# Order of the scalar engine's last evacuations in a DLRM tower kernel (embedding pick and gather, pairwise dots, three dense layers)

A Trainium2 kernel in raw Bass, reviewed for correctness before it was run.

## The reference

~~~python
import numpy as np
import jax
import jax.numpy as jnp
def _softmax(x, axis=-1):
    return jax.nn.softmax(x, axis=axis)
def _gelu(x):
    return jax.nn.gelu(x, approximate=True)
def _silu(x):
    return jax.nn.silu(x)
def _sigmoid(x):
    return jax.nn.sigmoid(x)
def _layernorm(x, axis=-1, eps=1e-05):
    m = jnp.mean(x, axis=axis, keepdims=True)
    v = jnp.var(x, axis=axis, keepdims=True)
    return (x - m) / jnp.sqrt(v + eps)
def _scatter_add(tgt, idx, src, axis=0):
    return tgt.at[idx].add(src)
def _segment_sum(src, seg, n):
    return jax.ops.segment_sum(src, seg, n)
kernel_name = 'mk_dlrm_tower_d1_rec_r8_de08eb'
def setup_inputs(seed: int=0):
    np.random.seed(seed)
    _w = jnp.asarray
    def _rec_inputs():
        import jax
        import jax.numpy as jnp
        _tk = jax.random.key(seed)
        dense_ctx = jax.random.normal(jax.random.fold_in(_tk, 190), (512, 16), jnp.float32)
        ids = jnp.stack([jax.random.randint(jax.random.fold_in(_tk, 200 + f), (512,), 0, v, jnp.int32) for f, v in enumerate([1000, 1250, 1250, 125000, 12500, 1000, 12500, 12500, 12500, 12500, 1250, 1000, 1000, 1000, 1250, 12500, 1250, 1250, 1250, 12500, 12500, 1000, 1000, 1000, 1250, 1250, 1000, 1000, 1000, 1250, 1250, 1250])], axis=1)
        tbl_0 = 0.05 * jax.random.normal(jax.random.fold_in(_tk, 500 + 0), (1000, 128), jnp.float32)
        tbl_1 = 0.05 * jax.random.normal(jax.random.fold_in(_tk, 500 + 1), (1250, 128), jnp.float32)
        tbl_2 = 0.05 * jax.random.normal(jax.random.fold_in(_tk, 500 + 2), (1250, 128), jnp.float32)
        tbl_3 = 0.05 * jax.random.normal(jax.random.fold_in(_tk, 500 + 3), (125000, 128), jnp.float32)
        tbl_4 = 0.05 * jax.random.normal(jax.random.fold_in(_tk, 500 + 4), (12500, 128), jnp.float32)
        tbl_5 = 0.05 * jax.random.normal(jax.random.fold_in(_tk, 500 + 5), (1000, 128), jnp.float32)
        tbl_6 = 0.05 * jax.random.normal(jax.random.fold_in(_tk, 500 + 6), (12500, 128), jnp.float32)
        tbl_7 = 0.05 * jax.random.normal(jax.random.fold_in(_tk, 500 + 7), (12500, 128), jnp.float32)
        tbl_8 = 0.05 * jax.random.normal(jax.random.fold_in(_tk, 500 + 8), (12500, 128), jnp.float32)
        tbl_9 = 0.05 * jax.random.normal(jax.random.fold_in(_tk, 500 + 9), (12500, 128), jnp.float32)
        tbl_10 = 0.05 * jax.random.normal(jax.random.fold_in(_tk, 500 + 10), (1250, 128), jnp.float32)
        tbl_11 = 0.05 * jax.random.normal(jax.random.fold_in(_tk, 500 + 11), (1000, 128), jnp.float32)
        tbl_12 = 0.05 * jax.random.normal(jax.random.fold_in(_tk, 500 + 12), (1000, 128), jnp.float32)
        tbl_13 = 0.05 * jax.random.normal(jax.random.fold_in(_tk, 500 + 13), (1000, 128), jnp.float32)
        tbl_14 = 0.05 * jax.random.normal(jax.random.fold_in(_tk, 500 + 14), (1250, 128), jnp.float32)
        tbl_15 = 0.05 * jax.random.normal(jax.random.fold_in(_tk, 500 + 15), (12500, 128), jnp.float32)
        tbl_16 = 0.05 * jax.random.normal(jax.random.fold_in(_tk, 500 + 16), (1250, 128), jnp.float32)
        tbl_17 = 0.05 * jax.random.normal(jax.random.fold_in(_tk, 500 + 17), (1250, 128), jnp.float32)
        tbl_18 = 0.05 * jax.random.normal(jax.random.fold_in(_tk, 500 + 18), (1250, 128), jnp.float32)
        tbl_19 = 0.05 * jax.random.normal(jax.random.fold_in(_tk, 500 + 19), (12500, 128), jnp.float32)
        tbl_20 = 0.05 * jax.random.normal(jax.random.fold_in(_tk, 500 + 20), (12500, 128), jnp.float32)
        tbl_21 = 0.05 * jax.random.normal(jax.random.fold_in(_tk, 500 + 21), (1000, 128), jnp.float32)
        tbl_22 = 0.05 * jax.random.normal(jax.random.fold_in(_tk, 500 + 22), (1000, 128), jnp.float32)
        tbl_23 = 0.05 * jax.random.normal(jax.random.fold_in(_tk, 500 + 23), (1000, 128), jnp.float32)
        tbl_24 = 0.05 * jax.random.normal(jax.random.fold_in(_tk, 500 + 24), (1250, 128), jnp.float32)
        tbl_25 = 0.05 * jax.random.normal(jax.random.fold_in(_tk, 500 + 25), (1250, 128), jnp.float32)
        tbl_26 = 0.05 * jax.random.normal(jax.random.fold_in(_tk, 500 + 26), (1000, 128), jnp.float32)
        tbl_27 = 0.05 * jax.random.normal(jax.random.fold_in(_tk, 500 + 27), (1000, 128), jnp.float32)
        tbl_28 = 0.05 * jax.random.normal(jax.random.fold_in(_tk, 500 + 28), (1000, 128), jnp.float32)
        tbl_29 = 0.05 * jax.random.normal(jax.random.fold_in(_tk, 500 + 29), (1250, 128), jnp.float32)
        tbl_30 = 0.05 * jax.random.normal(jax.random.fold_in(_tk, 500 + 30), (1250, 128), jnp.float32)
        tbl_31 = 0.05 * jax.random.normal(jax.random.fold_in(_tk, 500 + 31), (1250, 128), jnp.float32)
        _rk = jax.random.fold_in(_tk, 7)
        W_top1 = 0.0441942 * jax.random.normal(jax.random.fold_in(_tk, 801), (512, 512), jnp.float32)
        W_top2 = 0.0441942 * jax.random.normal(jax.random.fold_in(_tk, 802), (512, 256), jnp.float32)
        W_top3 = 0.0625 * jax.random.normal(jax.random.fold_in(_tk, 803), (256, 1), jnp.float32)
        b_top1 = jnp.zeros((512,), jnp.float32)
        b_top2 = jnp.zeros((256,), jnp.float32)
        return (dense_ctx, ids, tbl_0, tbl_1, tbl_2, tbl_3, tbl_4, tbl_5, tbl_6, tbl_7, tbl_8, tbl_9, tbl_10, tbl_11, tbl_12, tbl_13, tbl_14, tbl_15, tbl_16, tbl_17, tbl_18, tbl_19, tbl_20, tbl_21, tbl_22, tbl_23, tbl_24, tbl_25, tbl_26, tbl_27, tbl_28, tbl_29, tbl_30, tbl_31, W_top1, b_top1, W_top2, b_top2, W_top3)
    dense_ctx, ids, tbl_0, tbl_1, tbl_2, tbl_3, tbl_4, tbl_5, tbl_6, tbl_7, tbl_8, tbl_9, tbl_10, tbl_11, tbl_12, tbl_13, tbl_14, tbl_15, tbl_16, tbl_17, tbl_18, tbl_19, tbl_20, tbl_21, tbl_22, tbl_23, tbl_24, tbl_25, tbl_26, tbl_27, tbl_28, tbl_29, tbl_30, tbl_31, W_top1, b_top1, W_top2, b_top2, W_top3 = _rec_inputs()
    def _L0_rec_setup():
        import jax, jax.numpy as jnp
        import numpy as np
        N_FEATS = 32
        EMBED_D = 128
        BATCH = 2048
        SELF_INTERACTION = False
        key = jax.random.key(seed)
        x = jax.random.normal(key, (BATCH, N_FEATS, EMBED_D), dtype=jnp.float32)
        return {'x': x}
    _L0_rec_all = _L0_rec_setup()
    _L0_rec_in = {k: v for k, v in _L0_rec_all.items() if k in ()}
    del _L0_rec_all
    return {'dense_ctx': dense_ctx, 'ids': ids, 'tbl_0': tbl_0, 'tbl_1': tbl_1, 'tbl_2': tbl_2, 'tbl_3': tbl_3, 'tbl_4': tbl_4, 'tbl_5': tbl_5, 'tbl_6': tbl_6, 'tbl_7': tbl_7, 'tbl_8': tbl_8, 'tbl_9': tbl_9, 'tbl_10': tbl_10, 'tbl_11': tbl_11, 'tbl_12': tbl_12, 'tbl_13': tbl_13, 'tbl_14': tbl_14, 'tbl_15': tbl_15, 'tbl_16': tbl_16, 'tbl_17': tbl_17, 'tbl_18': tbl_18, 'tbl_19': tbl_19, 'tbl_20': tbl_20, 'tbl_21': tbl_21, 'tbl_22': tbl_22, 'tbl_23': tbl_23, 'tbl_24': tbl_24, 'tbl_25': tbl_25, 'tbl_26': tbl_26, 'tbl_27': tbl_27, 'tbl_28': tbl_28, 'tbl_29': tbl_29, 'tbl_30': tbl_30, 'tbl_31': tbl_31, 'W_top1': W_top1, 'b_top1': b_top1, 'W_top2': W_top2, 'b_top2': b_top2, 'W_top3': W_top3}
def reference(dense_ctx, ids, tbl_0, tbl_1, tbl_2, tbl_3, tbl_4, tbl_5, tbl_6, tbl_7, tbl_8, tbl_9, tbl_10, tbl_11, tbl_12, tbl_13, tbl_14, tbl_15, tbl_16, tbl_17, tbl_18, tbl_19, tbl_20, tbl_21, tbl_22, tbl_23, tbl_24, tbl_25, tbl_26, tbl_27, tbl_28, tbl_29, tbl_30, tbl_31, W_top1, b_top1, W_top2, b_top2, W_top3):
    import jax
    import jax.numpy as jnp
    def _L0_rec_ref(x):
        import jax, jax.numpy as jnp
        import numpy as np
        N_FEATS = 32
        EMBED_D = 128
        BATCH = 2048
        SELF_INTERACTION = False
        B, N, D = x.shape
        dot = jnp.einsum('bnd,bmd->bnm', x, x)
        k = 0 if SELF_INTERACTION else 1
        iu, ju = jnp.triu_indices(N, k=k)
        flat = dot[:, iu, ju]
        return flat
    e = jnp.stack([tbl_0[ids[:, 0]], tbl_1[ids[:, 1]], tbl_2[ids[:, 2]], tbl_3[ids[:, 3]], tbl_4[ids[:, 4]], tbl_5[ids[:, 5]], tbl_6[ids[:, 6]], tbl_7[ids[:, 7]], tbl_8[ids[:, 8]], tbl_9[ids[:, 9]], tbl_10[ids[:, 10]], tbl_11[ids[:, 11]], tbl_12[ids[:, 12]], tbl_13[ids[:, 13]], tbl_14[ids[:, 14]], tbl_15[ids[:, 15]], tbl_16[ids[:, 16]], tbl_17[ids[:, 17]], tbl_18[ids[:, 18]], tbl_19[ids[:, 19]], tbl_20[ids[:, 20]], tbl_21[ids[:, 21]], tbl_22[ids[:, 22]], tbl_23[ids[:, 23]], tbl_24[ids[:, 24]], tbl_25[ids[:, 25]], tbl_26[ids[:, 26]], tbl_27[ids[:, 27]], tbl_28[ids[:, 28]], tbl_29[ids[:, 29]], tbl_30[ids[:, 30]], tbl_31[ids[:, 31]]], axis=1)
    z = _L0_rec_ref(e)
    z = z.reshape(z.shape[0], -1)
    h = jnp.concatenate([z, dense_ctx], axis=1)
    h = jnp.maximum(h @ W_top1 + b_top1, 0.0)
    h = jnp.maximum(h @ W_top2 + b_top2, 0.0)
    y = h @ W_top3
    return y
_drawn_inputs = setup_inputs
def setup_inputs(seed=0):
    import zlib
    import numpy as np
    out = dict(_drawn_inputs(seed))
    spreads = {'b_top1': (0.0, 0.1), 'b_top2': (0.0, 0.1)}
    factors = {}
    for name, (base, spread) in spreads.items():
        noise = np.random.default_rng([zlib.crc32(name.encode()), seed]).standard_normal(out[name].shape)
        drawn = base * np.exp(spread * noise) if base else spread * noise
        out[name] = jnp.asarray(drawn.astype(out[name].dtype))
    for name, factor in factors.items():
        out[name] = (out[name] * factor).astype(out[name].dtype)
    return out
~~~

## The kernel before

This version deadlocked:

~~~text
DeadlockException: Deadlock detected!
simulate(): machine quiescent with 42 timeline(s) still parked — deadlock:
  core 0 I-155: parked on SemWait { wait: SyncWait { sync_type: semaphore, id: 155, ant_name: Some("dots_act"), wait_mode: sem_ge_imm, wait_value: Some(8), wait_reg: None }, receive_overhead_ns: 0 }
  core 0 I-1785: parked on DeviceAcquire { device: Engine { engine: PE, component: WAIT_STAGE }, role: OTHER, parts: DeviceParts { mask: 65535, mode: 0 } }
  core 0 I-1785: parked on SemWait { wait: SyncWait { sync_type: semaphore, id: 153, ant_name: Some("emb_ready"), wait_mode: sem_ge_imm, wait_value: Some(18), wait_reg: None }, receive_overhead_ns: 29 }
  core 0 I-1786: parked on DeviceAcquire { device: Engine { engine: PE, component: WAIT_STAGE }, role: OTHER, parts: DeviceParts { mask: 65535, mode: 0 } }
  core 0 I-1787: parked on DeviceAcquire { device: Engine { engine: PE, component: WAIT_STAGE }, role: OTHER, parts: DeviceParts { mask: 65535, mode: 0 } }
  core 0 I-1788: parked on DeviceAcquire { device: Engine { engine: PE, component: WAIT_STAGE }, role: OTHER, parts: DeviceParts { mask: 65535, mode: 0 } }
  core 0 I-1789: parked on DeviceAcquire { device: Engine { engine: PE, component: WAIT_STAGE }, role: OTHER, parts: DeviceParts { mask: 65535, mode: 0 } }
  core 0 I-1790: parked on DeviceAcquire { device: Engine { engine: PE, component: WAIT_STAGE }, role: OTHER, parts: DeviceParts { mask: 65535, mode: 0 } }
[cut]
~~~

~~~python
import concourse.bass as bass
from concourse import mybir
from contextlib import ExitStack
P = 128
B, F, D = 512, 32, 128
ROWS = [1000, 1250, 1250, 125000, 12500, 1000, 12500, 12500, 12500, 12500, 1250, 1000, 1000, 1000,
        1250, 12500, 1250, 1250, 1250, 12500, 12500, 1000, 1000, 1000, 1250, 1250, 1000, 1000,
        1000, 1250, 1250, 1250]
PICK = 14
PICKED = sorted(range(F), key=lambda f: (ROWS[f], f))[:PICK]
GATHERED = [f for f in range(F) if f not in PICKED]
SLOTS = GATHERED + PICKED
GF = len(GATHERED)
KR = [-(-ROWS[f] // P) for f in PICKED]
KRMAX = max(KR)
CHUNK0 = [sum(KR[:t]) for t in range(PICK + 1)]
STEPS = sorted(set(KR))
BLK, GRP, SUB = 128, 64, 32
BLOCKS = B // BLK
TURN_AFTER = [1, 3, 4, 6, 7, 9, 10, 12, 13]
TB = 4
PAIR_BANKS = 1 + 2 * BLK // SUB
NB = B // (2 * BLK) * PAIR_BANKS
TABLES_HELD, IDS_HELD, HOT, ROWS_HELD = 3, 4, 12, 8
CTX = 16
PAIR_K = 16
PC = F * PAIR_K // P
H1, H2 = 512, 256
N1, N2 = H1 // P, H2 // P
def build(nc, row_ids, pick_ids, tables, picked, context, w1, w2, small, y):
    f32, f32r, i32 = mybir.dt.float32, mybir.dt.float32r, mybir.dt.int32
    ALU = mybir.AluOpType
    ACT = mybir.ActivationFunctionType
    ctx = ExitStack()
    with ctx:
        def sb(name, shape, dt):
            return ctx.enter_context(nc.sbuf_tensor(name, shape, dt))
        def pb(name, shape):
            return ctx.enter_context(nc.psum_tensor(name, shape, f32))
        def sem(name):
            return ctx.enter_context(nc.semaphore(name))
        ident = sb("ident", [P, P], f32)
        id_sb = sb("id_sb", [P, 2, NB * TB], i32)
        row_no = sb("row_no", [P, NB * TB], i32)
        rows = sb("rows", [P, ROWS_HELD, TB, D], f32)
        emb = sb("emb", [P, B, F], f32)
        own_row_i = sb("own_row_i", [P, len(STEPS), KRMAX], i32)
        own_row = sb("own_row", [P, len(STEPS), KRMAX], f32)
        less_row = sb("less_row", [P, len(STEPS), KRMAX], f32)
        pick_id = sb("pick_id", [P, IDS_HELD, B], mybir.dt.int16)
        home = sb("home", [P, 2 * 2 * F * BLK // 4], f32)
        table = home[:, 0:TABLES_HELD * KRMAX * D].rearrange("p (t n) -> p t n", t=TABLES_HELD)
        high = sb("high", [P, TABLES_HELD, KRMAX * D], f32r)
        low = sb("low", [P, TABLES_HELD, KRMAX * D], f32r)
        onehot = sb("onehot", [P, HOT, B], f32r)
        away = sb("away", [P, B], f32)
        dot_sb = [home[:, 2 * F * BLK // 4 * i:2 * F * BLK // 4 * (i + 1)].rearrange("p (c g) -> p c g", g=BLK // 4)
                  for i in range(2)]
        pairs = sb("pairs", [P, BLOCKS, 4, PC, BLK // 4], f32)
        w1_sb = sb("w1_sb", [P, PC, H1], f32)
        w2_sb = sb("w2_sb", [P, N1, H2], f32)
        small_sb = sb("small_sb", [P, N1 + 2 * N2], f32)
        h1 = sb("h1", [P, 2, N1, BLK], f32)
        h2 = sb("h2", [P, 2, N2, BLK], f32)
        y_row = sb("y_row", [1, B], f32)
        b1 = small_sb[:, 0:N1]
        b2 = small_sb[:, N1:N1 + N2]
        w3 = small_sb[:, N1 + N2:N1 + 2 * N2]
        turn_ps = [pb(f"turn_ps{i}", [P, TB * P]) for i in range(2)]
        dot_ps = [pb(f"dot_ps{i}", [P, GRP // 4, 2 * F]) for i in range(2)]
        pick_ps = [pb(f"pick_ps{i}", [P, B]) for i in range(2)]
        h1_ps = pick_ps[0]
        h2_ps = pick_ps[1]
        y_ps = h2_ps[0:1, N2 * BLK:(N2 + 1) * BLK]
        dots0 = dot_ps[0][:, :, :].rearrange("p g f -> p (g f)")
        last_h1_ps = [h1_ps[:, 0:BLK], turn_ps[0][:, 0:BLK], dots0[:, 0:BLK], dots0[:, 512:512 + BLK]]
        last_h2_ps = [h2_ps[:, 0:BLK], turn_ps[1][:, 0:BLK]]
        LAST = BLOCKS - 1
        dot_out = [nc.dram_tensor(f"dot_out{r}", (4, F * (F + 1), BLK // 4), f32).ap() for r in range(BLOCKS)]
        row_ids_in = sem("row_ids_in")
        pick_ids_in = [sem(f"pick_ids_in{t}") for t in range(PICK)]
        table_in = [sem(f"table_in{t}") for t in range(PICK)]
        context_in = sem("context_in")
        weights_in = sem("weights_in")
        rows_in = [sem(f"rows_in{i}") for i in range(ROWS_HELD)]
        stored = sem("stored")
        ident_ready = sem("ident_ready")
        own_rows_made = sem("own_rows_made")
        own_row_ready = sem("own_row_ready")
        less_row_ready = sem("less_row_ready")
        away_ready = sem("away_ready")
        row_no_ready = sem("row_no_ready")
        high_ready = sem("high_ready")
        low_ready = sem("low_ready")
        onehot_ready = sem("onehot_ready")
        last_onehot_ready = sem("last_onehot_ready")
        picked_done = sem("picked_done")
        pick_emb_ready = sem("pick_emb_ready")
        turned = sem("turned")
        emb_ready = sem("emb_ready")
        dots = sem("dots")
        dots_act = sem("dots_act")
        dots_dve = sem("dots_dve")
        dots_stored = [sem(f"dots_stored{r}") for r in range(BLOCKS)]
        pairs_in = [sem(f"pairs_in{r}") for r in range(BLOCKS)]
        h1_done = sem("h1_done")
        h1_act = sem("h1_act")
        h1_dve = sem("h1_dve")
        h2_done = sem("h2_done")
        h2_ready = sem("h2_ready")
        last_h2_act = sem("last_h2_act")
        y_done = sem("y_done")
        y_copied = sem("y_copied")
        def width(t):
            return KR[t] * D
        def copy_dots(copy, grp, half):
            g0 = GRP // 8 * half
            at = GRP // 4 * (grp % 2) + g0
            return copy(dot_sb[grp // 2 % 2][:, :, at:at + GRP // 8],
                        dot_ps[grp % 2][:, g0:g0 + GRP // 8, :].rearrange("p g c -> p c g"))
        block = ctx.enter_context(nc.Block())
        @block.sync
        def _(sp):
            sp.dma_start(id_sb[:, :, :], row_ids).then_inc(row_ids_in, 16)
            def small_loads():
                for r in range(BLOCKS):
                    sp.dma_start(dot_out[r][:, F * F:F * F + CTX, :], context[r]).then_inc(context_in, 16)
                sp.dma_start(small_sb[:, :], small).then_inc(weights_in, 16)
            def weights1(c):
                sp.dma_start(w1_sb[:, c:c + 2, :], w1[:, c:c + 2, :]).then_inc(weights_in, 16)
            def weights2():
                sp.dma_start(w2_sb[:, :, :], w2.rearrange("(c p) n -> p c n", p=P)).then_inc(weights_in, 16)
            for t in range(PICK):
                if t >= IDS_HELD:
                    sp.wait_ge(onehot_ready, CHUNK0[t - IDS_HELD + 1] - (t - IDS_HELD + 1))
                    sp.wait_ge(last_onehot_ready, t - IDS_HELD + 1)
                sp.dma_start(pick_id[:, t % IDS_HELD, :],
                             pick_ids[t:t + 1, :].broadcast_to([P, B])).then_inc(pick_ids_in[t], 16)
                if t >= TABLES_HELD:
                    sp.wait_ge(low_ready, t - TABLES_HELD + 1)
                sp.dma_start(table[:, t % TABLES_HELD, 0:width(t)],
                             picked[P * CHUNK0[t]:P * CHUNK0[t + 1], :].rearrange("(p k) d -> p (k d)", k=KR[t])
                             ).then_inc(table_in[t], 16)
                if t == 4:
                    small_loads()
                elif t in (6, 7):
                    weights1(2 * (t - 6))
                elif t == 8:
                    weights2()
            sp.wait_ge(context_in, 16 * BLOCKS)
            for r in range(BLOCKS):
                sp.wait_ge(dots_act, 2 * r + 2)
                sp.wait_ge(dots_dve, 2 * r + 2)
                for s in range(4):
                    sp.dma_start(dot_out[r][s, 0:F * F, :].rearrange("(a j) g -> a j g", j=F),
                                 dot_sb[r % 2][32 * s:32 * s + 32, F * (s % 2):F * (s % 2) + F, :]
                                 ).then_inc(dots_stored[r], 16)
                sp.wait_ge(dots_stored[r], 64)
                skewed = dot_out[r].rearrange("s (a x) g -> a s x g", x=F + 1)
                for q in range(4):
                    sp.dma_start(pairs[32 * q:32 * q + 32, r, :, :, :].rearrange("a s c g -> a s (c g)"),
                                 skewed[:, :, 1 + PC * q:1 + PC * (q + 1), :].rearrange("a s c g -> a s (c g)")
                                 ).then_inc(pairs_in[r], 16)
            sp.wait_ge(y_copied, BLOCKS)
            sp.dma_start(y.rearrange("b o -> o b"), y_row[:, :]).then_inc(stored, 16)
            sp.wait_ge(stored, 16)
        @block.gpsimd
        def _(pool):
            for i, k in enumerate(STEPS):
                pool.iota(own_row_i[:, i, 0:k], [[1, k]], base=0, channel_multiplier=k).then_inc(own_rows_made, 1)
            pool.memset(ident[:, :], 0.0).then_inc(ident_ready, 1)
            pool.wait_ge(ident_ready, 1)
            pool.affine_select(out=ident[:, :], in_=ident[:, :], compare_op=ALU.not_equal, fill=1.0,
                               base=0, pattern=[[-1, P]], channel_multiplier=1).then_inc(ident_ready, 1)
            pool.wait_ge(row_no_ready, 1)
            for k in range(NB):
                if k >= ROWS_HELD:
                    pool.wait_ge(turned, k - ROWS_HELD + 1)
                for i in range(TB):
                    c = k * TB + i
                    pool.indirect_dma_start(
                        rows[:, k % ROWS_HELD, i, :], None, tables,
                        bass.IndirectOffsetOnAxis(ap=row_no[:, c:c + 1], axis=0)
                    ).then_inc(rows_in[k % ROWS_HELD], 16)
        @block.vector
        def _(dve):
            def split_low(t):
                dve.wait_ge(high_ready, t + 1)
                if t >= TABLES_HELD:
                    dve.wait_ge(picked_done, CHUNK0[t - TABLES_HELD + 1])
                at = t % TABLES_HELD
                dve.tensor_tensor(low[:, at, 0:width(t)], table[:, at, 0:width(t)], high[:, at, 0:width(t)],
                                  ALU.subtract).then_inc(low_ready, 1)
            def make_onehots(t):
                dve.wait_ge(pick_ids_in[t], 16)
                i = STEPS.index(KR[t])
                for k in range(KR[t] - 1):
                    c = CHUNK0[t] + k
                    if c >= HOT:
                        dve.wait_ge(picked_done, c - HOT + 1)
                    dve.tensor_scalar(onehot[:, c % HOT, :], pick_id[:, t % IDS_HELD, :], own_row[:, i, k:k + 1],
                                      None, ALU.is_equal).then_inc(onehot_ready, 1)
            def relu(out, sums, bias, n):
                return dve.tensor_scalar(out, sums, bias[:, n:n + 1], 0.0, ALU.add, ALU.max)
            def h1_relu(r):
                dve.wait_ge(h1_done, r + 1)
                for n in range(N1):
                    last = relu(h1[:, r % 2, n, :], h1_ps[:, n * BLK:(n + 1) * BLK], b1, n)
                last.then_inc(h1_dve, 1)
            def last_h1_relu(n):
                dve.wait_ge(h1_done, LAST + n + 1)
                relu(h1[:, LAST % 2, n, :], last_h1_ps[n], b1, n).then_inc(h1_dve, 1)
            def h2_relu(r):
                dve.wait_ge(h2_done, r + 1)
                for n in range(N2):
                    last = relu(h2[:, r % 2, n, :], h2_ps[:, n * BLK:(n + 1) * BLK], b2, n)
                last.then_inc(h2_ready, 1)
            def dots_out(grp):
                dve.wait_ge(dots, 2 * grp + 2)
                if grp >= 4:
                    dve.wait_ge(dots_stored[grp // 2 - 2], 64)
                copy_dots(dve.tensor_copy, grp, 1).then_inc(dots_dve, 1)
            dve.wait_ge(row_ids_in, 16)
            dve.tensor_tensor(row_no[:, :], id_sb[:, 0, :], id_sb[:, 1, :].bitcast(f32), ALU.add).then_inc(row_no_ready, 1)
            dve.wait_ge(own_rows_made, len(STEPS))
            for i, k in enumerate(STEPS):
                dve.tensor_copy(own_row[:, i, 0:k], own_row_i[:, i, 0:k]).then_inc(own_row_ready, 1)
            dve.wait_ge(own_row_ready, len(STEPS))
            for i, k in enumerate(STEPS):
                dve.tensor_scalar(less_row[:, i, 0:k], own_row[:, i, 0:k], -1.0, None, ALU.mult).then_inc(less_row_ready, 1)
            for t in range(PICK):
                split_low(t)
                make_onehots(t)
            for grp in range(5):
                dots_out(grp)
            h1_relu(0)
            h1_relu(1)
            h2_relu(0)
            dots_out(5)
            h2_relu(1)
            dots_out(6)
            h1_relu(2)
            h2_relu(2)
            dots_out(7)
            last_h1_relu(1)
            last_h1_relu(3)
            dve.wait_ge(h2_done, LAST + 2)
            relu(h2[:, LAST % 2, 1, :], last_h2_ps[1], b2, 1).then_inc(h2_ready, 1)
        @block.scalar
        def _(act):
            def copy(out, in_):
                return act.activation(out, in_, ACT.Copy)
            def split_high(t):
                act.wait_ge(table_in[t], 16)
                if t >= TABLES_HELD:
                    act.wait_ge(picked_done, CHUNK0[t - TABLES_HELD + 1])
                at = t % TABLES_HELD
                copy(high[:, at, 0:width(t)], table[:, at, 0:width(t)]).then_inc(high_ready, 1)
            def make_last_onehot(t):
                i, k, c = STEPS.index(KR[t]), KR[t] - 1, CHUNK0[t + 1] - 1
                act.wait_ge(pick_ids_in[t], 16)
                if t == 0:
                    act.wait_ge(less_row_ready, len(STEPS))
                else:
                    act.wait_ge(last_onehot_ready, t)
                act.activation(away[:, :], pick_id[:, t % IDS_HELD, :], ACT.Abs,
                               bias=less_row[:, i, k:k + 1]).then_inc(away_ready, 1)
                act.wait_ge(away_ready, t + 1)
                if c >= HOT:
                    act.wait_ge(picked_done, c - HOT + 1)
                act.activation(onehot[:, c % HOT, :], away[:, :], ACT.Relu, bias=1.0, scale=-1.0
                               ).then_inc(last_onehot_ready, 1)
            def pick_out(t):
                act.wait_ge(picked_done, CHUNK0[t + 1])
                copy(emb[:, :, GF + t], pick_ps[t % 2][:, :]).then_inc(pick_emb_ready, 1)
            def emb_out(k):
                act.wait_ge(turned, k + 1)
                r, u = divmod(k, PAIR_BANKS)
                if u == 0:
                    out = emb[:, 2 * BLK * r:2 * BLK * (r + 1), 16:18].rearrange("p (i b) f -> p i b f", i=TB)
                else:
                    b0 = 2 * BLK * r + SUB * (u - 1)
                    out = emb[:, b0:b0 + SUB, 0:16].rearrange("p b (i f) -> p i b f", i=TB)
                f = 2 if u == 0 else 4
                copy(out, turn_ps[k % 2][:, :].rearrange("p (i b f) -> p i b f", i=TB, f=f)).then_inc(emb_ready, 1)
            def dots_out(grp):
                act.wait_ge(dots, 2 * grp + 1)
                if grp >= 4:
                    act.wait_ge(dots_stored[grp // 2 - 2], 64)
                copy_dots(copy, grp, 0).then_inc(dots_act, 1)
            def last_h1_relu(n):
                act.wait_ge(h1_done, LAST + n + 1)
                act.activation(h1[:, LAST % 2, n, :], last_h1_ps[n], ACT.Relu,
                               bias=b1[:, n:n + 1]).then_inc(h1_act, 1)
            def y_out(r):
                act.wait_ge(y_done, r + 1)
                out = y_row[:, BLK * r:BLK * (r + 1)].rearrange("p (g s) -> p s g", s=4)
                copy(out, y_ps.rearrange("p (s g) -> p s g", s=4)).then_inc(y_copied, 1)
            split_high(0)
            make_last_onehot(0)
            split_high(1)
            make_last_onehot(1)
            split_high(2)
            for t in range(PICK):
                if t + 2 < PICK:
                    make_last_onehot(t + 2)
                pick_out(t)
                if t + 3 < PICK:
                    split_high(t + 3)
                if t in TURN_AFTER:
                    emb_out(TURN_AFTER.index(t))
            dots_out(0)
            dots_out(1)
            emb_out(9)
            dots_out(2)
            dots_out(3)
            emb_out(10)
            emb_out(11)
            dots_out(4)
            emb_out(12)
            emb_out(13)
            dots_out(5)
            y_out(0)
            y_out(1)
            emb_out(14)
            emb_out(15)
            dots_out(6)
            emb_out(16)
            y_out(2)
            emb_out(17)
            dots_out(7)
            last_h1_relu(0)
            last_h1_relu(2)
            act.wait_ge(h2_done, LAST + 1)
            act.activation(h2[:, LAST % 2, 0, :], last_h2_ps[0], ACT.Relu, bias=b2[:, 0:1]).then_inc(last_h2_act, 1)
            y_out(3)
        @block.tensor
        def _(pe):
            def pick(t):
                if t >= 2:
                    pe.wait_ge(pick_emb_ready, t - 1)
                pe.wait_ge(low_ready, t + 1)
                at, out = t % TABLES_HELD, pick_ps[t % 2][:, :]
                for k in range(KR[t]):
                    c = CHUNK0[t] + k
                    if k < KR[t] - 1:
                        pe.wait_ge(onehot_ready, c + 1 - t)
                    else:
                        pe.wait_ge(last_onehot_ready, t + 1)
                    pe.matmul(out, high[:, at, D * k:D * (k + 1)], onehot[:, c % HOT, :],
                              start=(k == 0), stop=False)
                    pe.matmul(out, low[:, at, D * k:D * (k + 1)], onehot[:, c % HOT, :],
                              start=False, stop=(k == KR[t] - 1)).then_inc(picked_done, 1)
            def turn(k):
                pe.wait_ge(rows_in[k % ROWS_HELD], 16 * TB * (k // ROWS_HELD + 1))
                if k >= 2:
                    pe.wait_ge(emb_ready, k - 1)
                for i in range(TB):
                    last = pe.transpose(turn_ps[k % 2][:, i * P:(i + 1) * P], rows[:, k % ROWS_HELD, i, :], ident[:, :])
                last.then_inc(turned, 1)
            def dot(grp, half):
                r = grp // 2
                pe.wait_ge(emb_ready, r // 2 * PAIR_BANKS + 4 * (r % 2) + 2 * (grp % 2) + half + 2)
                if half == 0 and grp >= 2:
                    pe.wait_ge(dots_act, grp - 1)
                    pe.wait_ge(dots_dve, grp - 1)
                for i in range(GRP // 4 * half, GRP // 4 * (half + 1)):
                    g, h = divmod(i, 2)
                    b = GRP * grp + 2 * i
                    e = emb[:, b:b + 2, :].rearrange("p b f -> p (b f)")
                    last = pe.matmul(dot_ps[grp % 2][64 * h:64 * h + 64, g, :], e, e, start=True, stop=True,
                                     tile_position=(0, 64 * h))
                last.then_inc(dots, 1)
            def layer1(r):
                pe.wait_ge(pairs_in[r], 64)
                if r:
                    pe.wait_ge(h1_dve, r)
                for n in range(N1):
                    out = last_h1_ps[n] if r == LAST else h1_ps[:, n * BLK:(n + 1) * BLK]
                    for c in range(PC):
                        last = pe.matmul(out, w1_sb[:, c, n * P:(n + 1) * P], pairs[:, r, :, c, :],
                                         start=(c == 0), stop=(c == PC - 1))
                    if r == LAST or n == N1 - 1:
                        last.then_inc(h1_done, 1)
            def layer2(r):
                pe.wait_ge(h1_dve, r + 1)
                if r:
                    pe.wait_ge(h2_ready, r)
                    pe.wait_ge(y_copied, r)
                for n in range(N2):
                    for c in range(N1):
                        last = pe.matmul(h2_ps[:, n * BLK:(n + 1) * BLK], w2_sb[:, c, n * P:(n + 1) * P],
                                         h1[:, r % 2, c, :], start=(c == 0), stop=(c == N1 - 1))
                last.then_inc(h2_done, 1)
            def last_layer2():
                pe.wait_ge(h2_ready, LAST)
                pe.wait_ge(y_copied, LAST)
                for c in range(N1):
                    if c % 2:
                        pe.wait_ge(h1_dve, LAST + c // 2 + 1)
                    else:
                        pe.wait_ge(h1_act, c // 2 + 1)
                    for n in range(N2):
                        last = pe.matmul(last_h2_ps[n], w2_sb[:, c, n * P:(n + 1) * P], h1[:, LAST % 2, c, :],
                                         start=(c == 0), stop=(c == N1 - 1))
                        if c == N1 - 1:
                            last.then_inc(h2_done, 1)
            def last_layer3():
                pe.wait_ge(last_h2_act, 1)
                pe.matmul(y_ps, w3[:, 0:1], h2[:, LAST % 2, 0, :], start=True, stop=False)
                pe.wait_ge(h2_ready, LAST + 1)
                pe.matmul(y_ps, w3[:, 1:2], h2[:, LAST % 2, 1, :], start=False, stop=True).then_inc(y_done, 1)
            def layer3(r):
                pe.wait_ge(h2_ready, r + 1)
                for c in range(N2):
                    last = pe.matmul(y_ps, w3[:, c:c + 1], h2[:, r % 2, c, :], start=(c == 0), stop=(c == N2 - 1))
                last.then_inc(y_done, 1)
            def dot_group(grp):
                dot(grp, 0)
                dot(grp, 1)
            pe.wait_ge(ident_ready, 2)
            for t in range(PICK):
                pick(t)
                if t in TURN_AFTER:
                    turn(TURN_AFTER.index(t))
            pe.wait_ge(pick_emb_ready, PICK)
            dot_group(0)
            dot_group(1)
            turn(9)
            dot_group(2)
            dot_group(3)
            turn(10)
            turn(11)
            dot_group(4)
            pe.wait_ge(weights_in, 64)
            layer1(0)
            turn(12)
            layer1(1)
            layer2(0)
            turn(13)
            dot_group(5)
            layer3(0)
            layer2(1)
            turn(14)
            layer3(1)
            turn(15)
            dot_group(6)
            layer1(2)
            turn(16)
            dot(7, 0)
            layer2(2)
            turn(17)
            dot(7, 1)
            layer3(2)
            layer1(LAST)
            last_layer2()
            last_layer3()
def layout(inputs):
    import numpy as np
    ids = np.asarray(inputs["ids"])
    tbl = [np.asarray(inputs[f"tbl_{f}"]) for f in range(F)]
    start = np.cumsum([0] + [ROWS[f] for f in GATHERED])[:GF].astype(np.float32)
    def by_gather(a):
        out = []
        for k in range(NB):
            r, u = divmod(k, PAIR_BANKS)
            of = a[2 * BLK * r:2 * BLK * (r + 1)]
            if u == 0:
                out += [of[GRP * i:GRP * (i + 1), 16:18] for i in range(TB)]
            else:
                out += [of[SUB * (u - 1):SUB * u, 4 * i:4 * i + 4] for i in range(TB)]
        return np.stack([x.reshape(P) for x in out], axis=1)
    starts = by_gather(np.broadcast_to(start, (B, GF)))
    row_ids = np.stack([by_gather(ids[:, GATHERED]), starts.view(ids.dtype)], axis=1)
    order = np.arange(B).reshape(BLOCKS, BLK // 4, 4).transpose(0, 2, 1).reshape(B)
    context = np.asarray(inputs["dense_ctx"])[order].T.reshape(CTX, BLOCKS, 4, BLK // 4).transpose(1, 2, 0, 3)
    w_top1 = np.asarray(inputs["W_top1"])
    place = np.zeros((F, F), np.int64)
    iu, ju = np.triu_indices(F, k=1)
    place[iu, ju] = place[ju, iu] = np.arange(len(iu))
    w1 = np.zeros((F, PAIR_K, H1), w_top1.dtype)
    for a in range(F - 1):
        for k in range(PAIR_K):
            i, j = divmod((F + 1) * a + k + 1, F)
            w1[a, k] = w_top1[place[SLOTS[i], SLOTS[j]]]
    w1[F - 1] = w_top1[len(iu):]
    small = np.concatenate([np.asarray(inputs["b_top1"]).reshape(N1, P).T,
                            np.asarray(inputs["b_top2"]).reshape(N2, P).T,
                            np.asarray(inputs["W_top3"]).reshape(N2, P).T], axis=1)
    return {
        "row_ids": np.ascontiguousarray(row_ids),
        "pick_ids": np.ascontiguousarray(np.ascontiguousarray(ids[:, PICKED].T).view(np.int16)[:, ::2]),
        "tables": np.concatenate([tbl[f] for f in GATHERED]),
        "picked": np.concatenate([np.pad(tbl[f], ((0, P * k - ROWS[f]), (0, 0))) for f, k in zip(PICKED, KR)]),
        "context": np.ascontiguousarray(context),
        "w1": np.ascontiguousarray(
            w1.reshape(F, 4, PC, H1).transpose(1, 0, 2, 3).reshape(P, PC, H1)),
        "w2": np.asarray(inputs["W_top2"]),
        "small": np.ascontiguousarray(small),
    }
def kernel(**inputs):
    import concourse.bacc as bacc
    from concourse.bass_utils import run_bass_kernel_spmd
    nc = bacc.Bacc("TRN2", target_bir_lowering=False, num_devices=1)
    arrays = layout(inputs)
    aps = [nc.dram_tensor(n, a.shape, mybir.dt.from_np(a.dtype), kind="ExternalInput").ap()
           for n, a in arrays.items()]
    y = nc.dram_tensor("y", (B, 1), mybir.dt.float32, kind="ExternalOutput").ap()
    build(nc, *aps, y)
    return run_bass_kernel_spmd(nc, [arrays], core_ids=[0]).results[0]["y"]
~~~

## The change

The kernel hand-schedules a DLRM tower over five engines with explicit semaphores, and the previous version stopped with the tensor engine waiting for an embedding copy. The change puts the third block's output copy, `y_out(2)`, after the final embedding copy and the final half group of dots on the scalar engine. That engine then serves the last dots before it waits for `layer3(2)`, which the tensor engine issues only after those dots. No arithmetic, buffer or semaphore count changes.

~~~diff
--- before.py
+++ after.py
@@ -325,11 +325,11 @@
             emb_out(14)
             emb_out(15)
             dots_out(6)
             emb_out(16)
-            y_out(2)
             emb_out(17)
             dots_out(7)
+            y_out(2)
             last_h1_relu(0)
             last_h1_relu(2)
             act.wait_ge(h2_done, LAST + 1)
             act.activation(h2[:, LAST % 2, 0, :], last_h2_ps[0], ACT.Relu, bias=b2[:, 0:1]).then_inc(last_h2_act, 1)
~~~

## The check

The check is the build for the chip, then a run in the instruction-level simulator with its race detector on. The run must end, and the outputs must be finite and agree with the reference within bounds. The ways it can end:

A. it passes
B. a data race: two accesses to the same memory (SBUF, PSUM or DRAM) that nothing orders, a PSUM bank conflict among them
C. a semaphore race: a wait that different increments can meet, or an increment or clear that is not ordered with a wait and can change what the wait sees
D. deadlock or hang: instructions wait on each other for ever, whether the build finds the cycle, the simulator stops, or the run times out
E. NaN or inf turns up in an output or on the way
F. wrong values: finite, but they differ from the reference by more than the check allows
G. a read of memory that was never written or still holds another tile's data, or an access out of bounds
H. the build refuses the kernel: no space, an operand or instruction that the hardware rules do not allow, or a check of the builder such as low-precision accumulation
I. the chip stops the program with an error

## The review, before the run

**The reported cycle.** PE was parked on `emb_ready` >= 18, which is `dot(7, 1)`: 9 + 4 + 2 + 1 + 2 = 18. The 18th increment is `emb_out(17)`. ACT stood in `y_out(2)` on `y_done` >= 3, which `layer3(2)` gives, and PE issues that after `dot(7, 1)`. SP's wait for `dots_act` 8 was a consequence.

**New order, wait by wait.**
- `emb_out(17)` needs `turned` 18. `turn(17)` needs `emb_ready` >= 16 and its gathered rows, and it stands after `layer2(2)`. That layer needs `h1_dve` 3, `h2_ready` 2 and `y_copied` 2, all given by earlier work.
- ACT's `dots_out(7)` needs `dots` 15 from `dot(7, 0)`, plus `dots_stored[1]` at 64. SP's r=1 trip gives the latter after `dots_act` 4 and `dots_dve` 4.
- DVE runs `h2_relu(2)` (`h2_done` 3) before `dots_out(7)` (`dots` 16). PE issues `layer2(2)` before `dot(7, 1)`, so the orders agree.
- `y_out(2)` needs `y_done` 3. `layer3(2)` needs only `h2_ready` 3. Between them PE waits for nothing that ACT does later.
- SP's r=3 trip needs `dots_act` 8 and `dots_dve` 8, both reachable now. It then feeds `pairs_in[3]` with 4 x 16 = 64 for `layer1(LAST)`.

**The tail that the earlier run never reached.**
- `h1_done`: three blocks give 3, then one increment per n gives 4 to 7. `last_h1_relu(n)` waits for `LAST + n + 1` = 4 + n.
- `h1_dve`: 3, then n=1 gives 4 and n=3 gives 5. `last_layer2` asks for 4 at c=1 and 5 at c=3. `h1_act` is asked for 1 and 2, and ACT gives both after `y_out(2)`.
- `last_layer2` waits for `y_copied` 3. `y_out(2)` precedes `last_h1_relu(0)` on ACT, so this closes.
- `h2_done` reaches 4 and 5, matching the ACT and DVE waits. `last_h2_act` 1 and `h2_ready` 4 gate the last product. `y_done` 4 and `y_copied` 4 let SP store.

**PSUM reuse.** Eight banks: turn 2, dot 4, pick 2.
- `y_ps` shares `pick_ps[1]` with `h2_ps`. `layer3(2)` follows `h2_ready` 3 and the `y_copied` 2 wait in `layer2(2)`. `last_layer2` writes the bank only after `y_copied` 3. No group is open there when `layer3` starts one.
- `layer1(LAST)` uses four banks. `pick_ps[0]` is free by `h1_dve` 3. `turn_ps[0]` is free because `dot(7, 0)` waited for `emb_ready` 17. Both `dot_ps[0]` banks are free because `pairs_in[3]` follows `dots_act` 8 and `dots_dve` 8.
- `turn_ps[1]`, the second half of the last layer 2, was emptied by `emb_out(17)`, awaited in `dot(7, 1)`.
- ACT reads the first bank of `dot_ps[1]` in `dots_out(7)` while PE writes the second, since 8 x 64 columns is exactly 512. During `y_out(2)`, DVE may read `dot_ps[1]` and PE may write the `layer1(LAST)` banks. None is `pick_ps[1]`.

**SBUF reuse.** `dot_sb[1]` is rewritten after `dots_stored[1]` 64. `h1[:, 1]` and `h2[:, 1]` were last read by `layer2(1)` and `layer3(1)`, earlier in PE order than the matmuls whose completion releases the writers. `y_row` slices are disjoint. `home` holds tables, then dots; the first dots follow every `low_ready`.

**Semaphore races.** `weights_in` 64, `context_in` 64, `dots_stored` 64 and `pairs_in` 64 are full totals of their DMAs. `rows_in` is awaited at all four gathers of a slot, and the slot is refilled only after `turned`.

**Layout and values.** The skewed read covers pairs at distance 1 to 16, then 17 to 31 on wrapped rows: 31 x 16 = 496. Row 31 reaches index 1039, the last context row. `y_out` undoes the (s, g) order. The arithmetic is untouched, with a high plus low split for the picked rows. SBUF use is about 190 KiB per partition.

**Least trust.** The last block's split path, from `layer1(LAST)` to `y_out(3)`, because the deadlocked run gives no evidence about it. The counts and banks above close it on paper.

Chances: A 91%, B 3%, C 1%, D 2%, E 0.5%, F 1.5%, G 0.5%, H 0.3%, I 0.2%.

Forecast: A

## The result

The version passed the check. It also gave the right result on a Trainium2 chip.

## Why

**The cycle that was removed.** In the earlier version ACT's order was `emb_out(16)`, `y_out(2)`, `emb_out(17)`, `dots_out(7)`. PE's order was, and still is, `layer2(2)`, `turn(17)`, `dot(7, 1)`, `layer3(2)`.

PE in `dot(7, 1)` waited for `emb_ready` at 9 + 4 + 2 + 1 + 2 = 18. The 18th increment is `emb_out(17)`, which stood on ACT behind `y_out(2)`. That copy waits for `y_done` 3, which `layer3(2)` gives, and `layer3(2)` stands on PE behind `dot(7, 1)`. Each engine's holder lay behind its own waiter.

The report shows PE parked on `emb_ready` 18. It also shows a wait for `dots_act` 8, which only SP's last trip asks for. The printed part has no line for ACT, so its place in `y_out(2)` follows from the code.

**Why the new place works.** `emb_out(17)` now waits only for `turned` 18. `turn(17)` precedes `dot(7, 1)` on PE and asks for `emb_ready` 16. After `emb_out(17)` PE can run `dot(7, 1)` and then `layer3(2)`, which needs `h2_ready` 3. DVE gives that in `h2_relu(2)`, before its own `dots_out(7)`. So `y_done` 3 arrives without anything ACT does after `y_out(2)`.

By the code, the place has two limits. `y_out(2)` must follow `emb_out(17)`. It must also precede ACT's `act.wait_ge(h2_done, LAST + 1)`, because `last_layer2` has `pe.wait_ge(y_copied, LAST)` before its first matmul. Placed below that `h2_done` wait, it would close a new cycle: ACT waiting for `last_layer2`, PE waiting for `y_out(2)` (not run). Between `emb_out(17)` and `dots_out(7)` it would also complete, since `dot(7, 1)` asks only for `emb_ready` 18, and `dot(7, 0)` before it only for `dots_act` 6 of ACT's dots copies (not run).

**The bank that the late copy reads.** `y_ps` is a slice of `h2_ps`, which is `pick_ps[1]`, and `last_h2_ps[0]` lies in the same bank. `pe.wait_ge(y_copied, LAST)` keeps PE's next write there behind `y_out(2)`. In this order `h1_act` 1, which ACT gives in `last_h1_relu(0)` after `y_out(2)`, also stands before that write; with the copy placed after `last_h1_relu(0)`, the `y_copied` wait alone would keep PE's write and ACT's read apart (not run). `layer1(LAST)` may overlap the copy, but it writes `pick_ps[0]`, `turn_ps[0]` and the two banks of `dot_ps[0]`.

**Two sums open at once.** `last_layer2` loops over `c` outside `n`, so both sums stay open together. `last_h2_ps` puts them in `pick_ps[1]` and `turn_ps[1]`. In one bank, the second sum's `start=True` would clear the written bits of the first, and its next matmul would overwrite the partial sum, as the Trainium skill's PSUM page describes (not run).

**The split last dots.** Of `dots`, ACT's `dots_out(7)` asks for 15 and not 16, so it may read while PE writes the second half. Half a tile is 8 x 64 = 512 fp32, one whole bank, so the two stay in separate banks.

**What the evidence settles.** The two versions differ only in the position of one call. One deadlocked and the other passed, which pins the deadlock to that order. The pass also covers the tail from `layer1(LAST)` to `y_out(3)`, which the earlier run could not reach. It does not show how much each individual wait in that tail matters, nor whether the new place is the fastest.

## On a chip

The check's race detector looks for accesses that nothing orders, while the Trainium skill's PSUM page says that a bank collision on silicon can return wrong data near the edge of the overlap even without an error. Here the chip also gave the right result, so nothing of that kind showed; how many chip runs were made is not shown.

## The review in hindsight

The forecast was right. The deciding step was placing both engines' orders side by side and concluding, in the item on `y_out(2)` and `layer3(2)`: "Between them PE waits for nothing that ACT does later." The `emb_ready` count of 18 tied the reported wait to `emb_out(17)`, and the code supplied the rest.

The review then went on to the tail that the deadlocked run had never reached. It matched `h1_done` 4 to 7, `h1_dve` 4 and 5, `h2_done` 4 and 5 and `y_copied` 3 against their waits, and the pass bears those out.

One small looseness: "ACT stood in `y_out(2)`" reads as if the report said it, but the printed part lists no such line. It is a deduction from the code, and a sound one.

## What to carry to other kernels

When a call moves within one engine's hand-written order, write that engine's sequence beside that of the engine it trades semaphores with, and check that each wait's producer does not lie behind something the waiter itself still has to supply. Find both limits of the moved call: the earlier copy that must not wait behind it, and the later wait that needs its own increment. After a deadlock is cleared, count the waits of the code beyond the stop as well, since the earlier run says nothing about them.
